# A change to a kernel

A Trainium2 kernel in raw Bass. Each change is traced through the code before it is run; then its result is given, and at the end why.

## The inputs

The reference program's inputs, by name, type and shape:

~~~text
L0_attn_a_x: float32 [8, 512, 256]
L0_attn_a_W_in: float32 [1024, 256]
L0_attn_a_conv_w: float32 [512, 4]
L0_attn_a_conv_b: float32 [512]
L0_attn_a_W_x: float32 [96, 512]
L0_attn_a_W_dt: float32 [512, 64]
L0_attn_a_b_dt: float32 [512]
L0_attn_a_A_log: float32 [512, 16]
L0_attn_a_Dp: float32 [512]
L0_attn_a_W_out: float32 [256, 512]
L0_attn_b_q_w: float32 [256, 256]
L0_attn_b_k_w: float32 [256, 256]
L0_attn_b_v_w: float32 [256, 256]
L0_attn_b_conv_q_w: float32 [256, 4]
L0_attn_b_conv_k_w: float32 [256, 4]
L0_attn_b_conv_v_w: float32 [256, 4]
L0_attn_b_b_w: float32 [256, 8]
L0_attn_b_mix_w: float32 [256, 8]
L0_attn_b_mix_b: float32 [8]
L0_attn_b_mix_bias: float32 [8]
L0_attn_b_o_norm_w: float32 [32]
L0_attn_b_o_w: float32 [256, 256]
L0_ffn_gate_w: float32 [32, 256]
L0_ffn_gate_b: float32 [32]
L0_ffn_w1: float32 [32, 257, 1024]
L0_ffn_w2: float32 [32, 1025, 256]
~~~

## The kernel

This version passes the check below. Parts that the changes do not touch are left out, as marked.

~~~python
from contextlib import ExitStack
import concourse.bass as bass
from concourse import mybir
ALU = mybir.AluOpType
ACT = mybir.ActivationFunctionType
F32 = mybir.dt.float32
AX_X = mybir.AxisListType.X
ds = bass.ds
P = 128
B, L, D = 8, 512, 256
ST = L // P
KD = D // P
BANK = 512
EPS = 1e-5
DI, NS, RK, KC = 512, 16, 64, 4
DT = DI // P
H, DK, C = 8, 32, 32
HS = P // DK
NC = L // C
# ... lines 20 to 24 left out
QB = 4
HALVES = B // QB
MH = HID // P
class Mem:
    def __init__(self, nc, ctx):
        self.nc, self.ctx, self.sems = nc, ctx, []
    def sb(self, name, *shape):
        return self.ctx.enter_context(self.nc.sbuf_tensor(name, list(shape), F32))
# ... lines 33 to 44 left out
    def wait(self, passed=None):
# ... lines 46 to 52 left out
class NormSems:
    def __init__(self, m, tag):
        self.stats, self.turn, self.mv, self.std, self.rstd, self.xln = (
            m.sem(f"{tag}_{s}") for s in ("ln_stats", "ln_turn", "ln_mean_var", "ln_std", "ln_rstd", "ln_done"))
# ... lines 57 to 62 left out
def norm_vector(nc, dve, b, x, out, nb, ns):
# ... lines 64 to 71 left out
    for st in range(ST):
        nc.vector.tensor_scalar(out[:, st, :], x[:, st, :], nb.mv[:, st, 0:1], nb.rstd[:, st:st + 1],
                                ALU.subtract, ALU.mult).then_inc(ns.xln, 1)
def norm_scalar(nc, act, b, nb, ns, eps):
    act.wait_ge(ns.mv, ST * (b + 1))
    nc.scalar.activation(nb.std[:, :], nb.mv[:, :, 1], ACT.Sqrt, bias=eps[:, :]).then_inc(ns.std, 1)
def transpose_tiles(nc, xln, ident, banks, done):
    for kt in range(KD):
        for st in range(ST):
            ins = nc.tensor.transpose(banks[kt][:, st * P:(st + 1) * P], xln[:, st, kt * P:(kt + 1) * P], ident[:, :])
        ins.then_inc(done, 1)
# ... lines 83 to 101 left out
def mamba_phase(nc, banks, consts, x_in, x_out, prm, scratch, delta_dram, dx_dram):
    ident, eps = consts["ident"], consts["eps"]
    ybank, mbank = banks[0:2], banks[2:4]
    NJ = P // 32
    NG4 = NS // NJ
    CB = P // 32
    RING = 5
    CHUNKS = 3
    QPB = DT * NG4
# ... lines 111 to 117 stand in the diff
        pool_upto.append(n_pool)
    vector_upto = [k + 1 - pool_upto[k] for k in range(NK)]
    ZBANK = (0, 1, 1, 0)
# ... lines 121 to 127 stand in the diff
        conv_w = m.sb("conv_w", P, DT, KC)
        conv_b = m.sb("conv_b", P, DT)
        b_dt = m.sb("b_dt", P, DT)
# ... lines 131 to 133 left out
        dp_diag = m.sb("dp_diag", P, DT, P)
# ... lines 135 to 137 left out
        x_res = m.sb("x_res", P, ST, D)
        bn = m.sb("bn_stats", P, ST, 6)
        mv = m.sb("mean_var", P, ST, 2)
# ... lines 141 to 162 stand in the diff
            "sum_done", "y_gated", "out_psum", "out_added", "x_stored")}
        N_PARAMS = 2 + NJ
        def xbank(b, t):
            return mbank[t % 2] if b else banks[4 + t]
        def dbank(b, t):
            return mbank[DBANK[t]] if b else banks[4 + t]
        def half(k):
            return k // 32, k // 8 % 4, k // 2 % 4, k % 2
        def decay_bank(k):
            return banks.whole[:, 4 + 2 * (k % 2):6 + 2 * (k % 2), :]
        with nc.Block() as block:
            @block.sync
            def _(sp):
                def load_x(b):
                    if b:
                        sp.wait_ge(S["xt_psum"], KD * b)
                    sp.dma_start(x[:, :, :], token_major(x_in, b)).then_inc(S["x_loaded"], 16)
                def store_bc(b):
                    sp.wait_ge(S["dbc_ready"], b + 1)
                    sp.dma_start(scratch[b], dbc[RK:RK + 2 * NS, :]).then_inc(S["bc_stored"], 16)
# ... lines 183 to 188 left out
                def load_bc(b):
                    sp.wait_ge(S["bc_stored"], 16 * (b + 1))
# ... lines 191 to 194 left out
                    load_replicated(b, 1)
                def store_delta(b, t):
                    sp.wait_ge(S["delta_ready"], DT * b + t + 1)
# ... lines 198 to 204 stand in the diff
                    if u >= CHUNKS:
                        sp.wait_ge(S["decay_ready"], 8 * (u - CHUNKS + 1))
                        sp.wait_ge(S["bx_ready"], 4 * (u - CHUNKS + 1))
                    for dst, src, sem in ((delta_rep, delta_dram, "delta_loaded"), (dx_rep, dx_dram, "dx_loaded")):
# ... lines 209 to 212 left out
                def load_residual(b):
                    if b:
                        sp.wait_ge(S["x_stored"], 16 * b)
                    sp.dma_start(x_res[:, :, :], token_major(x_in, b)).then_inc(S["res_loaded"], 16)
                def store_x(b):
# ... lines 218 to 226 stand in the diff
                for j in range(NJ):
                    sp.dma_start(a_log[32 * j:32 * j + 32, :, :],
                                 prm["A_log"].rearrange("(c d) n -> d c n", d=32)).then_inc(S["params_loaded"], 16)
                sp.dma_start(dp[:, :], prm["DpT"]).then_inc(S["params_loaded"], 16)
                sp.dma_start(w_out[:, :, :], prm["W_outT"].rearrange("(k p) n -> p k n", p=P)).then_inc(
                    S["params_loaded"], 16)
                load_x(1)
                store_bc(0)
                sp.wait_ge(S["bc_stored"], 16)
# ... lines 236 to 243 left out
                for b in range(B):
# ... lines 245 to 252 left out
                    if b + 1 < B:
                        store_bc(b + 1)
                        load_bc(b + 1)
                        for pair in ((0, 1), (2, 3)):
                            for t in pair:
                                store_delta(b + 1, t)
                            for t in pair:
                                store_dx(b + 1, t)
                            if pair[0] == 0:
# ... lines 262 to 265 left out
                sp.wait_ge(S["x_stored"], 16 * B)
            @block.gpsimd
            def _(pool):
# ... lines 269 to 277 stand in the diff
                    if q >= RING:
                        pool.wait_ge(S["sum_done"], q - RING + 1)
                    if g == 0:
# ... lines 281 to 283 left out
                    nc.gpsimd.tensor_tensor(ring[q % RING][:, :, :], dx_rep[u % CHUNKS][:, :, :],
                                            free_bcast(b_rep[q // QPB % 2][:, g, :], 1, CB), ALU.mult).then_inc(S["bx_ready"], 1)
                def times_c(k):
                    b, dt, g, s = half(k)
                    pool.wait_ge(S["scan_done"], k + 1)
                    if k % 32 == 1:
                        pool.wait_ge(S[f"c_loaded{b % 2}"], 64 * (b // 2 + 1))
                    pair = ring[k // 2 % RING][:, 2 * s:2 * s + 2, :]
# ... lines 292 to 302 stand in the diff
                            if by_pool(k):
                                times_c(k)
                    if q // QPB + 1 < B and q % QPB in (14, 15):
                        for t in (0, 1) if q % QPB == 14 else (2, 3):
                            delta_x(q // QPB + 1, t)
# ... lines 308 to 311 left out
            def _(act):
                def norm_root(b):
                    act.wait_ge(S["ln_mv"], ST * (b + 1))
                    nc.scalar.activation(lnv[:, :], mv[:, :, 1], ACT.Ln, bias=eps[:, :]).then_inc(S["ln_var"], 1)
                    act.wait_ge(S["ln_var"], b + 1)
                    nc.scalar.activation(rstd[:, :], lnv[:, :], ACT.Exp, scale=-0.5).then_inc(S["ln_rstd"], 1)
                def norm_apply(b):
                    act.wait_ge(S["ln_shift"], b + 1)
                    for st in range(ST):
                        ins = nc.scalar.activation(x[:, st, :], x[:, st, :], ACT.Identity, bias=nmr[:, st:st + 1],
                                                   scale=rstd[:, st:st + 1])
                    ins.then_inc(S["ln_done"], 1)
# ... lines 324 to 338 stand in the diff
                            act.wait_ge(S["conv_done"], t + 1)
                            nc.scalar.activation(xc[0][:, t, :], xc[0][:, t, :], ACT.Silu).then_inc(S["xc_ready"], 1)
                        return
                    act.wait_ge(S["conv_done"], DT * (b + 1))
                    nc.scalar.activation(xc[b % 2][:, :, :], xc[b % 2][:, :, :], ACT.Silu).then_inc(S["xc_ready"], 1)
                def z_silu(b, t):
                    act.wait_ge(S["z_psum"], DT * b + t + 1)
                    nc.scalar.activation(zs[b % 2][:, t, :], mbank[ZBANK[t]][:, :], ACT.Silu).then_inc(S["z_read"], 1)
                def copy_dbc(b):
                    act.wait_ge(S["dbc_psum"], b + 1)
                    if b:
                        act.wait_ge(S["bc_stored"], 16 * b)
                    nc.scalar.copy(dbc[:, :], mbank[0][0:RK + 2 * NS, :]).then_inc(S["dbc_ready"], 1)
                def softplus_parts(b, pair):
                    for t in pair:
                        act.wait_ge(S["delta_psum"], DT * b + t + 1)
                        if b:
                            act.wait_ge(S[f"d_stored{t}"], 32 * b)
                        nc.scalar.activation(delta[:, t, :], dbank(b, t)[:, :], ACT.Relu, bias=b_dt[:, t:t + 1])
                        nc.scalar.activation(dbank(b, t)[:, :], dbank(b, t)[:, :], ACT.Abs,
                                             bias=b_dt[:, t:t + 1]).then_inc(S["soft_abs"], 1)
                    for t in pair:
                        act.wait_ge(S["soft_abs"], DT * b + t + 1)
                        nc.scalar.activation(dbank(b, t)[:, :], dbank(b, t)[:, :], ACT.Exp,
                                             scale=-1.0).then_inc(S["soft_exp"], 1)
                    for t in pair:
                        act.wait_ge(S["soft_exp"], DT * b + t + 1)
                        nc.scalar.activation(dbank(b, t)[:, :], dbank(b, t)[:, :], ACT.Ln,
                                             bias=1.0).then_inc(S["soft_ln"], 1)
                def half_decay(k):
# ... lines 369 to 379 left out
                    if k < 2 or not by_pool(k - 2):
                        nc.scalar.copy(dec[:, :, 0], zeros[:, :])
                    for i in range(2):
                        c = 2 * s + i
                        ins = nc.scalar.activation(dec[:, i, 1:], delta_rep[u % CHUNKS][:, c, 1:], ACT.Exp,
                                                   scale=a_neg[:, dt * CB + c, g:g + 1])
                    ins.then_inc(S["decay_ready"], 1)
# ... lines 387 to 397 stand in the diff
                act.wait_ge(S["proj_loaded"], 16 * 3)
                for t in range(DT):
                    softplus_parts(0, (t,))
                act.wait_ge(S["params_loaded"], 16 * N_PARAMS)
                for j in range(NJ):
                    rows = slice(32 * j, 32 * j + 32)
                    nc.scalar.activation(a_neg[rows, :, :], a_log[rows, :, j:NS:NJ], ACT.Exp).then_inc(S["a_exp"], 1)
                act.wait_ge(S["a_ready"], 1)
                for k in range(NK):
# ... lines 407 to 418 left out
                            norm_root(n + 1)
                        if i == 27:
                            norm_apply(n + 1)
# ... lines 422 to 433 stand in the diff
                            z_silu(n, 1)
                            nc.scalar.preload_act_table_set("natural_log_exp_and_others")
                        if i == 20:
# ... lines 437 to 446 left out
            def _(dve):
                def norm_statistics(b):
                    dve.wait_ge(S["x_loaded"], 16 * (b + 1))
                    for st in range(ST):
                        nc.vector.bn_stats(bn[:, st, :], x[:, st, :]).then_inc(S["ln_stats"], 1)
                    dve.wait_ge(S["ln_stats"], ST * (b + 1))
                    for st in range(ST):
                        nc.vector.bn_aggr(mv[:, st, :], bn[:, st, :]).then_inc(S["ln_mv"], 1)
                def norm_shift(b):
# ... lines 456 to 473 stand in the diff
                        S["delta_ready"], 1)
                def gate_y(u):
                    b, dt = u // DT, u % DT
                    dve.wait_ge(S["sum_done"], 4 * (u + 1))
                    dve.wait_ge(S["z_read"], u + 1)
                    nc.vector.tensor_tensor(zs[b % 2][:, dt, :], ybank[dt % 2][:, :], zs[b % 2][:, dt, :],
                                            ALU.mult).then_inc(S["y_gated"], 1)
                def add_output(b):
                    dve.wait_ge(S["res_loaded"], 16 * (b + 1))
                    for i in range(2):
                        dve.wait_ge(S["out_psum"], 2 * b + i + 1)
                        pair = x_res[:, 2 * i:2 * i + 2, :].rearrange("p s d -> p (s d)")
                        nc.vector.tensor_tensor(pair, pair, mbank[i][:, :], ALU.add).then_inc(S["out_added"], 1)
                def half_scan(k):
# ... lines 488 to 492 left out
                    pair = ring[k // 2 % RING][:, 2 * s:2 * s + 2, :]
                    bx = pair.rearrange("p c l -> p (c l)")
                    nc.vector.tensor_tensor_scan(bx if by_pool(k) else flat, flat, bx, 0.0, ALU.mult, ALU.add).then_inc(
# ... lines 496 to 501 left out
                    nc.vector.tensor_tensor(pair, dec, free_bcast(c_rep[b % 2][:, g, :], 1, 2), ALU.mult).then_inc(
                        S["hc_vector"], 1)
                norm_statistics(0)
# ... lines 505 to 514 stand in the diff
                                            ALU.mult).then_inc(S["dp_diag"], 1)
                for t in range(DT):
                    softplus_sum(0, t)
                dve.wait_ge(S["a_exp"], NJ)
                nc.vector.tensor_scalar(a_neg[:, :, :], a_neg[:, :, :], -1.0, None, ALU.mult).then_inc(S["a_ready"], 1)
                norm_statistics(1)
                for k in range(NK):
# ... lines 522 to 529 left out
                            norm_statistics(n + 1)
                        if i == 25:
                            norm_shift(n + 1)
# ... lines 533 to 542 stand in the diff
                        if i == 26:
                            softplus_sum(n, 2)
                            softplus_sum(n, 3)
# ... lines 546 to 548 left out
            def _(pe):
                def transposes(b):
                    pe.wait_ge(S["ln_done"], b + 1)
                    for kt in range(KD):
                        if b:
                            pe.wait_ge(S["z_read"], DT * b - kt)
                        for st in range(ST):
# ... lines 556 to 566 stand in the diff
                        if b >= 2:
# ... lines 568 to 574 stand in the diff
                    elif b:
# ... lines 576 to 582 stand in the diff
                        pe.wait_ge(S["z_read"], DT * b + 1)
                    for k in range(DT):
                        if b == 0:
                            pe.wait_ge(S["xc_ready"], k + 1)
                        ins = nc.tensor.matmul(mbank[0][0:RK + 2 * NS, :], w_x[:, k, :], xc[b % 2][:, k, :],
                                               start=(k == 0), stop=(k == DT - 1))
                    ins.then_inc(S["dbc_psum"], 1)
                def project_delta(b, t):
                    pe.wait_ge(S["dbc_ready"], b + 1)
                    if b and t == 0:
                        pe.wait_ge(S["z_read"], DT * b + 2)
# ... lines 594 to 597 left out
                def project_out(b):
                    pe.wait_ge(S["y_gated"], DT * (b + 1))
                    if b + 2 < B:
                        pe.wait_ge(S["xt_ready"], KD * (b + 3))
                    else:
                        pe.wait_ge(S["z_read"], DT * B)
                        pe.wait_ge(S["out_added"], 2 * b)
                    for i in range(2):
                        for st in range(2 * i, 2 * i + 2):
                            for k in range(DT):
                                ins = nc.tensor.matmul(mbank[i][:, (st % 2) * D:(st % 2 + 1) * D],
# ... lines 609 to 611 left out
                def state_sum(q):
                    u, g = q // 4, q % 4
                    b, dt = u // DT, u % DT
                    bank = ybank[dt % 2]
                    if g == 0:
                        if u >= 2:
                            pe.wait_ge(S["y_gated"], u - 1)
                        nc.tensor.matmul(bank[:, :], dp_diag[:, dt, :], xc[b % 2][:, dt, :], start=True, stop=False,
                                         skip_group_check=True)
                    pe.wait_ge(S["hc_vector"], vector_upto[2 * q + 1])
                    pe.wait_ge(S["hc_pool"], pool_upto[2 * q + 1])
                    for c in range(CB):
# ... lines 624 to 631 stand in the diff
                project_dbc(0)
                for t in range(DT):
                    project_delta(0, t)
# ... lines 635 to 637 left out
                pe.wait_ge(S["params_loaded"], 16 * N_PARAMS)
                pe.wait_ge(S["dp_diag"], DT)
                pe.wait_ge(S["sel_ready"], 1)
# ... lines 641 to 670 left out
def moe_phase(nc, banks, consts, x_in, x_out, prm, tag):
    ident, eps = consts["ident"], consts["eps"]
    with ExitStack() as ctx:
        m = Mem(nc, ctx)
        weights = Weights(m, tag, prm["w1"], prm["w2"])
# ... lines 676 to 679 left out
        xt = [m.sb(f"{tag}_xt{i}", P, KD, L) for i in range(2)]
# ... lines 681 to 685 left out
        probs = [m.sb(f"{tag}_probs{i}", P, L) for i in range(HALVES)]
# ... lines 687 to 690 left out
        rest = [m.sb(f"{tag}_rest{i}", P, L) for i in range(HALVES)]
        route = m.sb(f"{tag}_route", P, HALVES, L)
# ... lines 693 to 697 left out
        hid = xt[0][:, :, :].rearrange("p k l -> p (k l)")
        hid_t = xt[1][:, :, :].rearrange("p k l -> p (k l)").rearrange("p (k c) -> p k c", c=P)
# ... lines 700 to 702 left out
        S = {k: m.sem(f"{tag}_{k}") for k in (
            "gate_loaded", "gate_b_loaded", "b2_loaded", "zeroed", "stats", "mv", "ln_var", "rstd", "std", "xln", "xt_psum",
            "xt_ready", "logit_psum", "soft0", "soft1", "exp_done", "route_ready", "route_t_psum", "route_t_ready",
            "mrg_psum", "mrg_ready", "merged_psum", "merged_ready", "mg_ready", "b1_loaded0", "b1_loaded1", "h_psum", "pre_ready",
            "gelu_ready", "ht_psum", "ht_ready", "o_psum", "o_ready", "sel_ready", "o_placed", "o_all_ready",
            "x_again", "y_psum", "y_added", "x_stored")}
        x_loaded = [m.sem(f"{tag}_x_loaded{b}") for b in range(B)]
        logit_bank = (banks[4], banks[7])
        TILES = B * ST
        with nc.Block() as block:
            @block.sync
            def _(sp):
                for b in range(B):
                    sp.dma_start(x[:, b, :, :], token_major(x_in, b)).then_inc(x_loaded[b], 16)
# ... lines 717 to 732 left out
            def _(pool):
# ... lines 734 to 746 left out
                nc.gpsimd.memset(sel[:, :, :, :], 0.0).then_inc(S["sel_ready"], 1)
                pool.wait_ge(S["sel_ready"], 1)
                for j in range(EG):
                    rows = slice(j * EQ, (j + 1) * EQ)
                    nc.gpsimd.affine_select(out=sel[rows, :, :, :], in_=sel[rows, :, :, :], compare_op=ALU.not_equal, fill=1.0,
                                            base=-j, pattern=[[-EG, NG], [P, HALVES], [1, P]],
                                            channel_multiplier=-E).then_inc(S["sel_ready"], 1)
# ... lines 754 to 757 left out
            def _(act):
                act.dma_start(gate[:, :, :], prm["gate_wT"].rearrange("(k p) e -> p k e", p=P)).then_inc(S["gate_loaded"], 16)
                for q in range(QB):
                    act.dma_start(gate_b[q * E:(q + 1) * E, :], prm["gate_b"].unsqueeze(1)).then_inc(S["gate_b_loaded"], 16)
                nc.scalar.preload_act_table_set("natural_log_exp_and_others")
                def root(b):
                    cols = slice(b * ST, (b + 1) * ST)
                    act.wait_ge(S["mv"], ST * (b + 1))
                    nc.scalar.activation(lnv[:, cols], mv[:, cols, 1], ACT.Ln, bias=eps[:, :]).then_inc(S["ln_var"], 1)
                    act.wait_ge(S["ln_var"], b + 1)
                    nc.scalar.activation(rstd[:, cols], lnv[:, cols], ACT.Exp, scale=-0.5).then_inc(S["rstd"], 1)
                def transposed(b):
                    for kt in range(KD):
                        act.wait_ge(S["xt_psum"], b * KD + kt + 1)
                        if b >= 2:
                            act.wait_ge(S["logit_psum"], b - 1)
                        nc.scalar.copy(xt[b % 2][:, kt, :], banks[2 * (b % 2) + kt][:, :]).then_inc(S["xt_ready"], 1)
                def exponential(half):
                    act.wait_ge(S[f"soft{half}"], 2)
                    nc.scalar.activation(probs[half][:, :], probs[half][:, :], ACT.Exp, bias=nmax[half][:, :],
                                         accum_out=total[half][:, :]).then_inc(S["exp_done"], 1)
                def restore(tiles):
                    act.wait_ge(S["std"], 1)
                    for t in tiles:
                        act.wait_ge(S["mrg_psum"], t // (QB * ST) + 1)
                        tile = x[:, t // ST, t % ST, :]
                        nc.scalar.activation(tile, tile, ACT.Identity, bias=mv[:, t, 0:1], scale=std[:, t:t + 1]).then_inc(
# ... lines 785 to 794 left out
                for n in range(NG):
# ... lines 796 to 798 left out
                    nc.scalar.copy(hid_t[:, MH // 2:, :].rearrange("p k c -> p (k c)"), banks[5][:, :]).then_inc(
# ... lines 800 to 803 left out
            def _(dve):
                def statistics(b):
                    dve.wait_ge(x_loaded[b], 16)
# ... lines 807 to 811 left out
                def normalise(b):
                    dve.wait_ge(S["rstd"], b + 1)
                    for t in range(b * ST, (b + 1) * ST):
                        tile = x[:, b, t % ST, :]
                        nc.vector.tensor_scalar(tile, tile, mv[:, t, 0:1], rstd[:, t:t + 1], ALU.subtract,
                                                ALU.mult).then_inc(S["xln"], 1)
                def logits_and_maximum(half):
                    ch = Chain(dve, S[f"soft{half}"], 0)
                    dve.wait_ge(S["logit_psum"], QB * (half + 1))
                    ch.step(nc.vector.tensor_scalar(probs[half][:, :], logit_bank[half][:, :], gate_b[:, :], None, ALU.add))
                    ch.wait()
                    ch.step(nc.vector.tensor_reduce(nmax[half][:, :], probs[half][:, :], AX_X, ALU.max, negate=True))
                def choose(half):
# ... lines 825 to 828 left out
                    ch.step(nc.vector.tensor_scalar(probs[half][:, :], probs[half][:, :], inv[half][:, :], None, ALU.mult))
# ... lines 830 to 892 left out
                for half in range(HALVES):
                    for c in range(2):
                        dve.wait_ge(S["y_psum"], 2 * half + c + 1)
                        for q in range(QB):
                            pair = x[:, half * QB + q, 2 * c:2 * c + 2, :].rearrange("p s d -> p (s d)")
# ... lines 898 to 904 left out
                    transpose_tiles(nc, x[:, b, :, :], ident, banks[2 * (b % 2):2 * (b % 2) + 2], S["xt_psum"])
# ... lines 906 to 987 left out
def delta_phase(nc, banks, consts, x_in, x_out, prm, n_scratch, t_scratch):
    ident, eps = consts["ident"], consts["eps"]
    NT = 3 * KD
    NP = 4
# ... lines 992 to 994 left out
    SPG = TAU * CT
# ... lines 996 to 998 left out
    ORDER = (2, 3, 0, 1, 4, 5)
# ... lines 1000 to 1007 left out
    with ExitStack() as ctx:
# ... lines 1009 to 1012 left out
        conv_w = m_.sb("conv_w_qkv", P, NT, KC)
# ... lines 1014 to 1028 left out
        xt = m_.sb("xt_delta", P, KD, L)
        xpad = m_.sb("xpad_qkv", P, NT, NP, KC - 1 + P)
# ... lines 1031 to 1066 left out
        S = {k: m_.sem("de_" + k) for k in (
            "qkv_loaded", "conv_loaded", "gates_loaded", "out_loaded", "zeroed", "neg_ident", "masks", "bias_ready", "w_o_ready", "lane_init", "x_loaded", "ln_stats", "ln_mv",
            "ln_var", "ln_rstd", "ln_shift", "ln_done", "xt_psum", "xt_ready", "carry", "qkv_psum", "qkv_read", "conv_step",
            "conv_done", "qk_feat", "v_feat", "sq_ready", "stat_psum", "stat_ready", "stat_t_psum", "ssq_ln", "gate_exp",
            "norms", "gate_one", "gate_ready", "one_minus_g", "lam_ready", "g1_ready", "lam_mask", "tok_psum", "tok_ready",
            "vn_ready", "vg_ready", "gram_psum", "n_read", "attn_read", "n_stored", "n_loaded0", "n_loaded1", "solve", "solve_pool", "t_stored",
# ... lines 1073 to 1119 left out
        with nc.Block() as block:
# ... lines 1121 to 1269 left out
            def _(act):
                def last_tap(w, j):
                    t, bank = ORDER[j], fbank[j % 2]
                    act.wait_ge(S["qkv_psum"], NT * w + j + 1)
                    act.wait_ge(S["carry"], w + 1)
                    if w:
                        act.wait_ge(S["qk_feat"], w)
                        act.wait_ge(S["v_feat"], w)
                    nc.scalar.copy(xpad[:, t, :, KC - 1:], bank[:, :].rearrange("c (p l) -> c p l", p=NP))
                    nc.scalar.activation(raw[:, t, :, :], bank[:, :].rearrange("c (p l) -> c p l", p=NP), ACT.Copy,
                                         scale=conv_w[:, t, KC - 1:KC]).then_inc(S["qkv_read"], 1)
# ... lines 1281 to 1285 left out
                def iteration(conv, front, solve, chain, tail):
                    a, f, c = conv, front, chain
                    for m in range(SLOTS):
                        n, phase = m // 4, m % 4
                        if chain is not None:
# ... lines 1291 to 1294 left out
                            if phase == 1:
                                act.wait_ge(S["u_psum"], k + 1)
                                nc.scalar.activation(u[:, :], u_bank[:, 0:D], ACT.Copy,
                                                     scale=-1.0 if k % SPG else 1.0).then_inc(S["u_ready"], 1)
# ... lines 1299 to 1336 left out
                        if conv is not None and m == 7:
                            act.wait_ge(S["ln_shift"], a + 1)
                            for n_ in range(CT):
                                ins = nc.scalar.activation(x[:, n_, :], x[:, n_, :], ACT.Identity, bias=nmr[:, n_:n_ + 1],
                                                           scale=rstd[:, n_:n_ + 1])
                            ins.then_inc(S["ln_done"], 1)
                        if front is not None and m == 8:
# ... lines 1344 to 1346 left out
                            nc.scalar.activation(st_sb[:, :], fbank[0][0:64, :], ACT.Identity,
                                                 bias=gate_bias_sum[:, :]).then_inc(S["stat_ready"], 1)
# ... lines 1349 to 1399 left out
            def _(dve):
                def taps(w, pair):
                    for k in range(KC - 1):
                        for q, j in enumerate(pair):
                            t = ORDER[j]
                            if k == 0:
                                dve.wait_ge(S["qkv_read"], NT * w + j + 1)
                            else:
                                dve.wait_ge(S["conv_step"], 2 * NT * w + 2 * pair[0] + 2 * (k - 1) + q + 1)
                            nc.vector.scalar_tensor_tensor(raw[:, t, :, :], xpad[:, t, :, k:k + P], conv_w[:, t, k:k + 1],
                                                           raw[:, t, :, :], ALU.mult, ALU.add).then_inc(
                                S["conv_step" if k < KC - 2 else "conv_done"], 1)
# ... lines 1412 to 1457 left out
                def iteration(conv, front, solve, chain, tail):
                    a, f, c = conv, front, chain
                    for m in range(SLOTS):
# ... lines 1461 to 1498 left out
                        if tail is not None and m == 7:
                            dve.wait_ge(S["res_loaded"], 64 * (tail + 1))
                            for half in range(2):
                                dve.wait_ge(S["out_psum"], 2 * tail + half + 1)
                                pair = x_res[:, 2 * half:2 * half + 2, :].rearrange("q n d -> q (n d)")
# ... lines 1504 to 1544 left out
            def _(pe):
# ... lines 1546 to 1612 left out
                def project(w, j):
                    t = ORDER[j]
                    if w == 0 and j == 0:
                        pe.wait_ge(S["qkv_loaded"], 16 * 3)
                    if j < 2:
                        pe.wait_ge(S["xt_ready"], KD * (w + 1))
                        if w:
                            pe.wait_ge(S["n_read"], HS * w)
                            pe.wait_ge(S["attn_read"], HS * w)
                    else:
                        pe.wait_ge(S["qkv_read"], NT * w + j - 1)
                    for kt in range(KD):
                        ins = nc.tensor.matmul(fbank[j % 2][:, :], w_qkv[:, kt, t * P:(t + 1) * P], xt[:, kt, :],
                                               start=(kt == 0), stop=(kt == KD - 1))
                    ins.then_inc(S["qkv_psum"], 1)
# ... lines 1628 to 1764 left out
def build(nc, a, out):
    ctx = ExitStack()
    with ctx:
        m = Mem(nc, ctx)
        banks = Banks(ctx.enter_context(nc.psum_tensor("psum", [P, 8, BANK], F32)))
        consts = {"ident": m.sb("ident", P, P), "eps": m.sb("eps", P, 1)}
# ... lines 1771 to 1773 left out
        dx_dram = nc.dram_tensor("dx_scratch", [B, DI, L], F32, kind="Internal").ap()
# ... lines 1775 to 1817 left out
~~~

## The check

Each version is built for the chip and then run in the instruction-level simulator with its race detector on. The run must end, and the outputs must be finite and agree with the reference within bounds. A version can fail by a data race, a semaphore race, a deadlock, NaN or inf, wrong values, a read of memory that it has not written, or a refusal by the build. The simulator fills memory that was never written with NaN and refuses most reads of bytes that still belong to an earlier tile.

## Change 1, to the kernel above

~~~diff
--- before.py
+++ after.py
@@ -111,7 +111,7 @@
     NQ = B * QPB
     NK = 2 * NQ
     def by_pool(k):
-        return k % 2 == 1 and (k // 2) % 4 != 3
+        return k % 2 == 1 and (k // 2) % 16 not in (3, 6, 9, 12, 15)
     pool_upto, n_pool = [], 0
     for k in range(NK):
         n_pool += by_pool(k)
@@ -121,7 +121,8 @@
     DBANK = (1, 0, 1, 0)
     with ExitStack() as ctx:
         m = Mem(nc, ctx)
-        w_in = m.sb("w_in", P, KD, 2 * DI)
+        w_z = m.sb("w_z", P, KD, DI)
+        w_conv = m.sb("w_conv", P, KD, KC, DI)
         w_x = m.sb("w_x", P, DT, RK + 2 * NS)
         w_dt = m.sb("w_dt", RK, DI)
         w_out = m.sb("w_out", P, DT, D)
@@ -141,22 +142,23 @@
         lnv = m.sb("ln_var", P, ST)
         rstd = m.sb("rstd", P, ST)
         nmr = m.sb("neg_mean_rstd", P, ST)
-        xt = m.sb("xt", P, KD, L)
-        xpad = [m.sb(f"xpad{i}", P, KC - 1 + L) for i in range(2)]
+        xt = m.sb("xt", P, KD, KC - 1 + L)
         zs = [m.sb(f"z_silu{i}", P, DT, L) for i in range(2)]
         xc = [m.sb(f"x_conv{i}", P, DT, L) for i in range(2)]
         dbc = m.sb("dbc", RK + 2 * NS, L)
         delta = m.sb("delta", P, DT, L)
-        dx = m.sb("delta_x", P, DT, L)
         delta_rep = [m.sb(f"delta_rep{i}", P, CB, L) for i in range(CHUNKS)]
         dx_rep = [m.sb(f"dx_rep{i}", P, CB, L) for i in range(CHUNKS)]
         b_rep = [m.sb(f"b_rep{i}", P, NG4, L) for i in range(2)]
         c_rep = [m.sb(f"c_rep{i}", P, NG4, L) for i in range(2)]
         ring = [m.sb(f"state{i}", P, CB, L) for i in range(RING)]
+        w_x_rows = ring[4][:, 0:KD, :]
+        w_x_cols = ring[4][:, KD:2 * KD, :].rearrange("p k l -> p (k l)").rearrange("p (t n) -> p t n", n=D)
+        conv_diag = ring[3][:, :, :].rearrange("p t (k c) -> p t k c", c=P)
         S = {k: m.sem("ma_" + k) for k in (
-            "params_loaded", "w_in_loaded", "conv_loaded", "proj_loaded", "a_exp", "a_ready", "dp_diag", "sel_ready", "pads_zero", "x_loaded", "res_loaded",
-            "ln_stats", "ln_mv", "ln_var", "ln_rstd", "ln_shift", "ln_done", "xt_psum", "xt_ready", "xp_psum", "xp_read",
-            "conv_step", "conv_done", "xc_ready", "z_psum", "z_read", "dbc_psum", "dbc_ready", "bc_stored",
+            "params_loaded", "w_x_loaded", "w_z_loaded", "conv_loaded", "proj_loaded", "a_exp", "a_ready", "dp_diag", "sel_ready", "pads_zero", "x_loaded", "res_loaded",
+            "ln_stats", "ln_mv", "ln_var", "ln_rstd", "ln_shift", "ln_done", "xt_psum", "xt_ready", "xp_psum",
+            "conv_done", "conv_diag", "w_turned", "w_cols", "w_conv_psum", "w_conv_act", "w_conv_dve", "xc_ready", "z_psum", "z_read", "dbc_psum", "dbc_ready", "bc_stored",
             "b_loaded0", "b_loaded1", "c_loaded0", "c_loaded1", "delta_psum", "soft_abs", "soft_exp", "soft_ln", "delta_ready", "dx_ready",
             "d_stored0", "d_stored1", "d_stored2", "d_stored3", "delta_loaded0", "delta_loaded1", "delta_loaded2",
             "dx_loaded0", "dx_loaded1", "dx_loaded2", "decay_ready", "bx_ready", "scan_done", "hc_vector", "hc_pool",
@@ -198,7 +200,7 @@
                     sp.dma_start(delta_dram[b, t * P:(t + 1) * P, :], delta[:, t, :]).then_inc(S[f"d_stored{t}"], 16)
                 def store_dx(b, t):
                     sp.wait_ge(S["dx_ready"], DT * b + t + 1)
-                    sp.dma_start(dx_dram[b, t * P:(t + 1) * P, :], dx[:, t, :]).then_inc(S[f"d_stored{t}"], 16)
+                    sp.dma_start(dx_dram[b, t * P:(t + 1) * P, :], delta[:, t, :]).then_inc(S[f"d_stored{t}"], 16)
                 def load_chunk(b, t):
                     u = DT * b + t
                     sp.wait_ge(S[f"d_stored{t}"], 32 * (b + 1))
@@ -218,9 +220,11 @@
                     sp.wait_ge(S["out_added"], 2 * b + 2)
                     sp.dma_start(token_major(x_out, b), x_res[:, :, :]).then_inc(S["x_stored"], 16)
                 load_x(0)
-                sp.dma_start(w_in[:, :, :], prm["W_inT"].rearrange("(k p) n -> p k n", p=P)).then_inc(S["w_in_loaded"], 16)
+                w_in = prm["W_inT"].rearrange("(k p) n -> p k n", p=P)
+                sp.dma_start(w_x_rows, w_in[:, :, 0:DI]).then_inc(S["w_x_loaded"], 16)
                 sp.dma_start(conv_w[:, :, :], prm["conv_w"].rearrange("(t p) k -> p t k", p=P)).then_inc(S["conv_loaded"], 16)
                 sp.dma_start(conv_b[:, :], prm["conv_bT"]).then_inc(S["conv_loaded"], 16)
+                sp.dma_start(w_z[:, :, :], w_in[:, :, DI:2 * DI]).then_inc(S["w_z_loaded"], 16)
                 for dst, src in ((w_x[:, :, :], prm["W_xT"].rearrange("(k p) n -> p k n", p=P)), (w_dt[:, :], prm["W_dtT"]),
                                  (b_dt[:, :], prm["b_dtT"])):
                     sp.dma_start(dst, src).then_inc(S["proj_loaded"], 16)
@@ -269,9 +273,8 @@
                 def delta_x(b, t):
                     pool.wait_ge(S["delta_ready"], DT * b + t + 1)
                     pool.wait_ge(S["xc_ready"], DT + b)
-                    if b:
-                        pool.wait_ge(S[f"d_stored{t}"], 32 * b)
-                    nc.gpsimd.tensor_tensor(dx[:, t, :], delta[:, t, :], xc[b % 2][:, t, :], ALU.mult).then_inc(
+                    pool.wait_ge(S[f"d_stored{t}"], 32 * b + 16)
+                    nc.gpsimd.tensor_tensor(delta[:, t, :], delta[:, t, :], xc[b % 2][:, t, :], ALU.mult).then_inc(
                         S["dx_ready"], 1)
                 def input_quad(q):
                     u, g = q // 4, q % 4
@@ -292,11 +295,12 @@
                     nc.gpsimd.tensor_tensor(pair, pair, free_bcast(c_rep[b % 2][:, g, :], 1, 2), ALU.mult).then_inc(
                         S["hc_pool"], 1)
                 nc.gpsimd.memset(zeros[:, :], 0.0).then_inc(S["pads_zero"], 1)
-                for i in range(2):
-                    nc.gpsimd.memset(xpad[i][:, 0:KC - 1], 0.0).then_inc(S["pads_zero"], 1)
+                nc.gpsimd.memset(xt[:, :, 0:KC - 1], 0.0).then_inc(S["pads_zero"], 1)
                 for t in range(DT):
                     delta_x(0, t)
                 for q in range(NQ):
+                    if q == 3:
+                        pool.wait_ge(S["w_conv_psum"], KD * DT)
                     input_quad(q)
                     if q >= 3:
                         for k in (2 * q - 6, 2 * q - 5):
@@ -324,15 +328,13 @@
                 def xt_copies(b):
                     for kt in range(KD):
                         act.wait_ge(S["xt_psum"], KD * b + kt + 1)
-                        nc.scalar.copy(xt[:, kt, :], mbank[kt][:, :]).then_inc(S["xt_ready"], 1)
-                def last_tap(b, t):
+                        nc.scalar.copy(xt[:, kt, KC - 1:], mbank[kt][:, :]).then_inc(S["xt_ready"], 1)
+                def conv_bias(b, t):
                     act.wait_ge(S["xp_psum"], DT * b + t + 1)
-                    if b == 0 and t >= 2:
-                        act.wait_ge(S["conv_done"], t - 1)
-                    bank = xbank(b, t)
-                    nc.scalar.copy(xpad[t % 2][:, KC - 1:], bank[:, :])
-                    nc.scalar.activation(bank[:, :], bank[:, :], ACT.Identity, bias=conv_b[:, t:t + 1],
-                                         scale=conv_w[:, t, KC - 1:KC]).then_inc(S["xp_read"], 1)
+                    if b >= 2:
+                        act.wait_ge(S["y_gated"], DT * (b - 1))
+                    nc.scalar.activation(xc[b % 2][:, t, :], xbank(b, t)[:, :], ACT.Identity,
+                                         bias=conv_b[:, t:t + 1]).then_inc(S["conv_done"], 1)
                 def conv_silu(b):
                     if b == 0:
                         for t in range(DT):
@@ -387,11 +389,18 @@
                 nc.scalar.preload_act_table_set("natural_log_exp_and_others")
                 norm_root(0)
                 norm_apply(0)
+                for t in range(DT):
+                    act.wait_ge(S["w_turned"], t + 1)
+                    nc.scalar.copy(w_x_cols[:, t, :], ybank[t // 2][:, (t % 2) * D:(t % 2 + 1) * D]).then_inc(S["w_cols"], 1)
                 xt_copies(0)
-                act.wait_ge(S["pads_zero"], 3)
+                for t in range(DT):
+                    act.wait_ge(S["w_conv_psum"], KD * t + 1)
+                    nc.scalar.copy(w_conv[:, 0, :, t * P:(t + 1) * P], banks[4 + KD * t % 4][:, :].rearrange(
+                        "i (k c) -> i k c", c=P)).then_inc(S["w_conv_act"], 1)
+                act.wait_ge(S["pads_zero"], 2)
                 act.wait_ge(S["conv_loaded"], 16 * 2)
                 for t in range(DT):
-                    last_tap(0, t)
+                    conv_bias(0, t)
                 conv_silu(0)
                 nc.scalar.preload_act_table_set("natural_log_exp_and_others")
                 copy_dbc(0)
@@ -422,12 +431,12 @@
                     if n < B:
                         if i == 5:
                             xt_copies(n)
-                        if i == 10:
-                            last_tap(n, 0)
-                            last_tap(n, 1)
-                        if i == 14:
-                            last_tap(n, 2)
-                            last_tap(n, 3)
+                        if i == 11:
+                            conv_bias(n, 0)
+                            conv_bias(n, 1)
+                        if i == 15:
+                            conv_bias(n, 2)
+                            conv_bias(n, 3)
                         if i == 18:
                             conv_silu(n)
                             z_silu(n, 0)
@@ -456,18 +465,6 @@
                     dve.wait_ge(S["ln_rstd"], b + 1)
                     nc.vector.scalar_tensor_tensor(nmr[:, :], mv[:, :, 0], -1.0, rstd[:, :], ALU.mult,
                                                    ALU.mult).then_inc(S["ln_shift"], 1)
-                def taps(b, pair):
-                    for k in range(KC - 1):
-                        for i, t in enumerate(pair):
-                            if k == 0:
-                                dve.wait_ge(S["xp_read"], DT * b + t + 1)
-                            else:
-                                dve.wait_ge(S["conv_step"], 2 * DT * b + 2 * pair[0] + len(pair) * (k - 1) + i + 1)
-                            bank = xbank(b, t)[:, :]
-                            out = bank if k < KC - 2 else xc[b % 2][:, t, :]
-                            nc.vector.scalar_tensor_tensor(out, xpad[t % 2][:, k:k + L], conv_w[:, t, k:k + 1], bank,
-                                                           ALU.mult, ALU.add).then_inc(
-                                S["conv_step"] if k < KC - 2 else S["conv_done"], 1)
                 def softplus_sum(b, t):
                     dve.wait_ge(S["soft_ln"], DT * b + t + 1)
                     nc.vector.tensor_tensor(delta[:, t, :], delta[:, t, :], dbank(b, t)[:, :], ALU.add).then_inc(
@@ -505,10 +502,15 @@
                 norm_shift(0)
                 nc.vector.tensor_reduce(sel[:, :], ident[:, :].rearrange("p (j d) -> p d j", d=32), AX_X,
                                         ALU.add).then_inc(S["sel_ready"], 1)
-                dve.wait_ge(S["pads_zero"], 3)
                 dve.wait_ge(S["conv_loaded"], 16 * 2)
                 for t in range(DT):
-                    taps(0, (t,))
+                    for k in range(KC):
+                        ins = nc.vector.tensor_scalar(conv_diag[:, t, k, :], ident[:, :], conv_w[:, t, k:k + 1], None, ALU.mult)
+                    ins.then_inc(S["conv_diag"], 1)
+                for t in range(DT):
+                    dve.wait_ge(S["w_conv_psum"], KD * t + 2)
+                    nc.vector.tensor_copy(w_conv[:, 1, :, t * P:(t + 1) * P], banks[4 + (KD * t + 1) % 4][:, :].rearrange(
+                        "i (k c) -> i k c", c=P)).then_inc(S["w_conv_dve"], 1)
                 dve.wait_ge(S["params_loaded"], 16 * N_PARAMS)
                 for t in range(DT):
                     nc.vector.tensor_scalar(dp_diag[:, t, :], ident[:, :], dp[:, t:t + 1], None,
@@ -533,10 +535,6 @@
                     if i == 9 and n >= 2:
                         add_output(n - 2)
                     if n < B:
-                        if i == 10:
-                            taps(n, (0, 1))
-                        if i == 14:
-                            taps(n, (2, 3))
                         if i == 23:
                             softplus_sum(n, 0)
                             softplus_sum(n, 1)
@@ -556,11 +554,23 @@
                             ins = nc.tensor.transpose(mbank[kt][:, st * P:(st + 1) * P], x[:, st, kt * P:(kt + 1) * P],
                                                       ident[:, :])
                         ins.then_inc(S["xt_psum"], 1)
-                def project(tile, bank, done):
-                    for k in range(KD):
-                        ins = nc.tensor.matmul(bank[:, :], w_in[:, k, tile * P:(tile + 1) * P], xt[:, k, :],
-                                               start=(k == 0), stop=(k == KD - 1))
-                    ins.then_inc(done, 1)
+                def weights_by_tap():
+                    for t in range(DT):
+                        for k in range(KD):
+                            ins = nc.tensor.transpose(ybank[t // 2][:, (t % 2) * D + k * P:(t % 2) * D + (k + 1) * P],
+                                                      w_x_rows[:, k, t * P:(t + 1) * P], ident[:, :])
+                        ins.then_inc(S["w_turned"], 1)
+                def weights_scaled():
+                    for t in range(DT):
+                        pe.wait_ge(S["w_cols"], t + 1)
+                        pe.wait_ge(S["conv_diag"], t + 1)
+                        if t >= 2:
+                            pe.wait_ge(S["w_conv_act"], t - 1)
+                            pe.wait_ge(S["w_conv_dve"], t - 1)
+                        for k in range(KD):
+                            nc.tensor.matmul(banks[4 + (KD * t + k) % 4][:, :], w_x_cols[:, t, k * P:(k + 1) * P],
+                                             conv_diag[:, t, :, :].rearrange("p k c -> p (k c)"),
+                                             start=True, stop=True).then_inc(S["w_conv_psum"], 1)
                 def project_x(b, t):
                     if t < 2:
                         pe.wait_ge(S["xt_ready"], KD * (b + 1))
@@ -568,7 +578,12 @@
                             pe.wait_ge(S["out_added"], 2 * (b - 1))
                     elif b:
                         pe.wait_ge(S["conv_done"], DT * b + t - 1)
-                    project(t, xbank(b, t), S["xp_psum"])
+                    bank = xbank(b, t)
+                    for j in range(KC):
+                        for k in range(KD):
+                            ins = nc.tensor.matmul(bank[:, :], w_conv[:, k, j, t * P:(t + 1) * P], xt[:, k, j:j + L],
+                                                   start=(j == 0 and k == 0), stop=(j == KC - 1 and k == KD - 1))
+                    ins.then_inc(S["xp_psum"], 1)
                 def project_z(b, t):
                     if t < 2:
                         pe.wait_ge(S["conv_done"], DT * b + t + 3)
@@ -576,7 +591,10 @@
                         pe.wait_ge(S["delta_ready"], DT * b + t + 1)
                     else:
                         pe.wait_ge(S["z_read"], 2)
-                    project(DT + t, mbank[ZBANK[t]], S["z_psum"])
+                    for k in range(KD):
+                        ins = nc.tensor.matmul(mbank[ZBANK[t]][:, :], w_z[:, k, t * P:(t + 1) * P], xt[:, k, KC - 1:],
+                                               start=(k == 0), stop=(k == KD - 1))
+                    ins.then_inc(S["z_psum"], 1)
                 def project_dbc(b):
                     if b:
                         pe.wait_ge(S["xc_ready"], DT + b)
@@ -624,8 +642,14 @@
                         ins = nc.tensor.matmul(bank[32 * c:32 * c + 32, :], sel[:, :], ring[q % RING][:, c, :],
                                                start=False, stop=(g == NG4 - 1), skip_group_check=True)
                     ins.then_inc(S["sum_done"], 1)
+                pe.wait_ge(S["w_x_loaded"], 16)
+                weights_by_tap()
                 transposes(0)
-                pe.wait_ge(S["w_in_loaded"], 16)
+                weights_scaled()
+                pe.wait_ge(S["pads_zero"], 2)
+                pe.wait_ge(S["w_conv_act"], DT)
+                pe.wait_ge(S["w_conv_dve"], DT)
+                pe.wait_ge(S["w_z_loaded"], 16)
                 for t in range(DT):
                     project_x(0, t)
                 pe.wait_ge(S["proj_loaded"], 16 * 3)
~~~

### Trace

1. The diff in order:
 - `by_pool`: 11 of 16 quads per batch instead of 12.
 - SBUF: `w_in` becomes `w_z` and `w_conv`. `xt` gains 3 columns. `xpad` and `dx` go. Three views are laid over `ring[3]` and `ring[4]`.
 - Semaphores: `w_in_loaded`, `xp_read`, `conv_step` go; eight arrive.
 - SP: `store_dx` sends `delta`; `W_inT` is loaded in two pieces.
 - Pool: `delta_x` in place after `d_stored`; memset of the `xt` pad; a wait at `q == 3`.
 - ACT: `conv_bias` replaces `last_tap`; `w_cols` and `w_conv` copies; slots 11 and 15.
 - DVE: `taps` goes; `conv_diag` and half of the `w_conv` copies arrive.
 - PE: `weights_by_tap`, `weights_scaled`, a convolution inside `project_x`, `w_z` in `project_z`.

2. Space per partition. Added: `w_z` 4096, `w_conv` 2·4·512·4 = 16384, `xt` 2·515·4 = 4120. Removed: `w_in` 8192, old `xt` 4096, `xpad` 2·2060 = 4120, `dx` 8192. That is 24600 against 24600, so no growth.

3. `by_pool`. QPB = 16, so the pattern repeats per batch. `pool_upto` and `vector_upto` are computed from it, and `state_sum` waits on both. `half_decay` re-zeroes column 0 `if k < 2 or not by_pool(k - 2)`. The scan writes `bx if by_pool(k) else flat`, so the bank of k-2 is spoiled exactly when Pool did not take it. k % 32 == 1 gives quad 0, still Pool's, so `times_c` still takes its `c_loaded` wait. The bank-reuse waits of `half_decay` are left out; the printed lines agree.

4. Views. `ring[4]` is [128,4,512]: `w_x_rows` is slots 0–1 ([128,2,512], the DMA's shape), `w_x_cols` is slots 2–3 as 4×256. `ring[3]` becomes [128,4,4,128]. Does Pool overwrite them too early? `input_quad(0..2)` writes rings 0–2. Before quad 3, `pool.wait_ge(S["w_conv_psum"], KD * DT)` asks for 8, the total of matmuls (4·2). They are the last readers of both views, and the transposes of `w_x_rows` precede them on PE, whose matmuls the Trainium skill's TensorE page says complete in program order. Closed.

5. Arithmetic. The transpose leaves `ybank[t//2][c, (t%2)*256 + 128k + i]` = W[128k+i, 128t+c]; the last one, t=3, k=1, ends at column 512 of bank 1. The scaling matmul gives out[i,(j,c')] = W[i,c']·conv_w[c',j] in 512 columns, one bank. `project_x` adds `w_conv[:,k,j,·]` times `xt[:,k,j:j+L]`; column j+l holds token l+j-3, which was `xpad[:, k:k+L]`. The last slice, j=3, is 3:515, inside 515. The old projection had no bias, so zero padding ahead of it equals zero padding after it. `conv_bias` adds the bias once. The values hold.

6. Banks of the scaling: 4+(2t+k)%4 gives 4,5 / 6,7 / 4,5 / 6,7. At t=2 PE waits for 1 on `w_conv_act` and `w_conv_dve`, at t=3 for 2. ACT reads `banks[4 + KD * t % 4]` = 4,6,4,6 after 2t+1; DVE reads 5,7,5,7 after 2t+2. Counts match, and no two engines share a bank. `project_x(0, t)` follows waits for 4 on both, covering the banks and `w_conv`.

7. `ybank`: could ACT's copy for t=0 meet PE's transposes for t=1? Both use bank 0: `w_turned` rises after t=0, and PE goes on into columns 256–511 while `copy(w_x_cols[:, 0, :], ybank[0][:, 0:256])` may start. No semaphore orders these two. The bytes are disjoint, but the Trainium skill's PSUM page says a TensorE write and a ScalarE read of one bank and quadrant at once collide, even at disjoint columns. In time, ACT reaches the copy only after `norm_root(0)` and four normalising activations, themselves after the `bn_stats` chain on x; PE needs only `w_x_loaded`, the next DMA. PE probably has left bank 0 by then. The exposure stays open, the same for t=2 and t=3 in bank 1. `state_sum` later writes `ybank` behind PE's wait `w_cols` ≥ 4.

8. Prologue order for a cycle. PE: `w_x_loaded`, transposes, `ln_done`, x transposes, then `w_cols` and `conv_diag`. ACT: `ln_done` first, then `w_turned`, `w_cols`, `xt_psum`, `w_conv_psum`. DVE: `norm_shift(0)`, `conv_diag`, then its copies. Each wait's source stands earlier on its queue. `ident`'s setup is left out; the old DVE reduction already read it with no Pool wait in this chain.

9. Pads. Two increments remain on `pads_zero`; ACT and PE both wait for 2. The memset writes `xt` columns 0–2 and `xt_copies` columns 3 on, so later batches keep the zeros. No printed wait still asks for 3.

10. `delta_x` in place. For b=0 it waits 16, for b=3 it waits 112 = 32·3+16. Can `store_dx(b,t)` supply this? It waits on `dx_ready`, which this instruction raises, so only the earlier stores and `store_delta(b,t)` can. `softplus_parts` at b waits 32·b, so both stores of b-1 have landed before `delta` is rewritten. Does it close a cycle with SP? SP issues `store_delta` for a pair before its `store_dx`; Pool takes the pairs in the same order, after `input_quad` 14 and 15. `load_chunk` waits at most on chunk u-3, whose quads Pool has issued. Lines 262–265 are left out; nothing printed forms a cycle.

11. Removed `taps`. `conv_done` is now ACT's, still one per tile. For b ≥ 1, tile 2 reuses `mbank[0]` after 4b+1 and tile 3 `mbank[1]` after 4b+2: exactly the reads by `conv_bias`. `project_z` t=0 waits 4b+3, t=1 waits 4b+4. `conv_silu` waits on `conv_done`, so ACT's read after its own write is fenced. Overwriting `xc[b%2]`: `y_gated` ≥ 4(b-1) means batch b-2 is gated, hence its `dp_diag` matmul and, through the chain of sums, its `delta_x` are done. With `add_output(n - 2)` at DVE slot 9, slot 11 can be reached.

12. `xt` reuse: `transposes(b)` waits `z_read` ≥ 4b for kt=0, so all projections of b-1 have read `xt` before `xt_copies(b)`. `w_z` is covered by `w_z_loaded` ≥ 16.

13. Weighing: values, counts, space and aliasing close. The riskiest new reuse, Pool's `ring[3]` and `ring[4]`, is closed by the wait for 8 on `w_conv_psum`. What remains is the shared bank of step 7, a bank conflict only if the detector judges whole banks without regard to time, or the schedule brings the two together. A pass is the likelier forecast, with a data race as the alternative.

Verdict before the run: it passes the check (chance of passing: 68 in 100).

### Result

The version failed with a data race.

~~~text
PsumBankConflict: PSUM bank conflict (core 0): Activation READ(psum) and the earlier PE WRITE(psum) both use PSUM bank 0, partitions 0-31, and nothing orders them: the earlier instruction is PE instruction #4 and engine Activation is only synchronized with PE instructions through #2.
Prior Instruction I-4331 :  PE Matmult out=[dt.float32@psum_set+384:[[4096, 128], [1, 128]]] in=[dt.float32@ident_set:[[128, 128], [1, 128]], dt.float32@state4_set+640:[[2048, 128], [1, 128]]] start_tensor_calc=True stop_tensor_calc=True is_transpose=True tile_size=(128, 128) tile_position=(0, 0)  update:S[ma_w_turned]++1
Current Instruction I-1329 : ACT TensorCopy wait:S[ma_w_turned]>=1 out=[dt.float32@state4_set+1024:[[2048, 128], [1, 256]]] in=[dt.float32@psum_set:[[4096, 128], [1, 256]]]  update:S[ma_w_cols]++1
~~~

## Trying a fix

Step 7 found it. ACT's first `w_x_cols` copy, waiting for `ma_w_turned` >= 1, is synchronised only through PE #2, while PE #4, the second transpose for t=1, also writes bank 0 and nothing orders the two. The wait must cover both tiles of each `ybank`: 2 for t=0 and 1, 4 for t=2 and 3.

~~~diff
--- before.py
+++ after.py
@@ -391,5 +391,5 @@
                 norm_apply(0)
                 for t in range(DT):
-                    act.wait_ge(S["w_turned"], t + 1)
+                    act.wait_ge(S["w_turned"], 2 * (t // 2) + 2)
                     nc.scalar.copy(w_x_cols[:, t, :], ybank[t // 2][:, (t % 2) * D:(t % 2 + 1) * D]).then_inc(S["w_cols"], 1)
                 xt_copies(0)
~~~

The waits become 2, 2, 4, 4, so all four transposes into a bank finish before ACT reads it. PE raises all four counts before its first wait on `w_cols`, so no cycle arises and no space changes. The `w_conv` banks each hold one matmul and need no such change. The remaining risk is a second fault behind this early one: left-out lines around the in-place `delta`, or the reused banks and slots of later batches. Chance of passing: 86 in 100.

The patched version passed the check.

The run confirms waits of 2, 2, 4, 4; the pass was not repeated on a chip. The patch cures the fault: it adds order only to the first copy out of each `ybank`, giving up that copy's overlap with the transposes of the bank's second tile. The forecast's "each hold one matmul" is true of any one moment: banks 4–7 each take two in turn, the second behind PE's waits. No other printed place needs mending.

## Why change 1 failed

The rule comes from the message: a read by one engine and a write by another in one PSUM bank and the same partitions fail when nothing orders them, and the result counts this as a data race. Before the change no printed prologue line put two tiles with separate counts side by side into one bank: `transposes` raises `xt_psum` once per bank, after all four of its transposes, and `xt_copies` waits for that count.

On a chip, the Trainium skill's PSUM page says a TensorE write and a ScalarE read in one bank and quadrant raise `PSUM_COLLISION` and spoil the read, disjoint columns included. Harm needs overlap in time, which no code rules out; not run on a chip.

The trace in hindsight. Step 7 found the pair and named it correctly: "No semaphore orders these two." It then discounted it with "PE probably has left bank 0 by then", a guess about time. Step 13 rightly named a detector that "judges whole banks without regard to time" as one way to fail, but went wrong in its weighing, which called a pass the likelier forecast. The message reports the shared bank and that "nothing orders them"; it names no overlap in time and no shared column. So the finding of step 7 was already the failure, and the forecast should have been a data race. The printed `act.wait_ge(S["w_turned"], t + 1)` beside `ybank[t // 2]` showed it: one bank, two tiles, one wait per tile. The recounts of steps 3, 6, 10 and 11 hold, and the patched version keeps those lines.

To carry over. When a PE loop packs two tiles into one PSUM bank and another engine drains it tile by tile, check that each drain is ordered against every write to that bank in the same partitions, the other tile's included: either the drain waits for the write, or the write waits for the drain. An estimate of which engine is earlier is no ordering.
